# A change to a kernel

A Trainium2 kernel in raw Bass. Each change is traced through the code before it is run; then its result is given, and at the end why.

## The inputs

The reference program's inputs, by name, type and shape:

~~~text
L0_attn_x: float32 [4, 512, 128]
L0_attn_Wqa: float32 [128, 64]
L0_attn_Wqb: float32 [64, 128]
L0_attn_Wkva: float32 [128, 32]
L0_attn_Wkvb: float32 [32, 64]
L0_attn_Wout: float32 [128, 128]
L0_attn_bout: float32 [128]
L0_ffn_wi: float32 [512, 128]
L0_ffn_bi: float32 [512]
L0_ffn_wo: float32 [128, 512]
L0_ffn_bo: float32 [128]
L0_ffn_lora_A: float32 [8, 16, 128]
L0_ffn_lora_B: float32 [8, 512, 16]
L0_ffn_gate_w: float32 [8, 128]
L0_ffn_gate_b: float32 [8]
~~~

## The kernel

This version passes the check below. Parts that the changes do not touch are left out, as marked.

~~~python
from contextlib import ExitStack
import concourse.bass as bass
from concourse import mybir
ALU = mybir.AluOpType
ACT = mybir.ActivationFunctionType
AX = mybir.AxisListType
F32 = mybir.dt.float32
BF16 = mybir.dt.bfloat16
P = 128
LN_EPS = 1e-5
MASKED = -1e30
# ... lines 12 to 23 stand in the diff
    if k < 3:
        return 1, 2 * (k - 1), 2, 2 * P
# ... lines 26 to 34 left out
def bass_preln_attention_moe_lora(nc: bass.Bass, x, w_q, w_kv, w_big, rows, tables, y):
    B, _, T, E = x.shape
    S = T * P
    D = 8
    H = E // D
    G = 4
    HG = H // G
    HK = H + G
    QL = w_q.shape[0]
    KVL = w_kv.shape[0]
    NE = 8
    R = P // NE
    FC = 4
    QKV = (HK + G) * D
    SCALE = float(D) ** -0.5
    assert S == 512 and E == P and HG == 4 and T == 4
    with ExitStack() as ctx:
        def sb(name, shape, dt=F32):
            return ctx.enter_context(nc.sbuf_tensor(name, shape, dt))
        def sem(name):
            return ctx.enter_context(nc.semaphore(name))
# ... lines 56 to 68 left out
        tab_sb = sb("tab_sb", [P, 2 * T * D + NE])
        cos_t = tab_sb[:, 0:T * D].rearrange("p (t o d) -> p t o d", t=T, o=1)
        sin_t = tab_sb[:, T * D:2 * T * D].rearrange("p (t o d) -> p t o d", t=T, o=1)
# ... lines 72 to 75 left out
        ident_f = sb("ident_f", [P, P])
        ident_b = sb("ident_b", [P, P], BF16)
        mask_b = sb("mask_b", [P, HG, P], BF16)
        neg_half = sb("neg_half", [P, T])
        x_sb = sb("x_sb", [P, T, E])
        st1 = sb("st1", [P, T, 6])
        mv1 = sb("mv1", [P, T, 2])
        ve1 = sb("ve1", [P, T])
        rstd1 = sb("rstd1", [P, T])
        xn1 = sb("xn1", [P, T, E])
        xn1_t = sb("xn1_t", [P, S])
        raw = sb("raw", [P, T, QKV])
        rot_a = sb("rot_a", [P, T, HK, D])
        rot_b = sb("rot_b", [P, T, HK, D])
        rq = sb("rq", [P, T * H, D])
        rk = sb("rk", [P, T * G, D])
        rest_q = sb("rest_q", [P, T * H, D])
        rest_k = sb("rest_k", [P, T * G, D])
        q_parts = sb("q_parts", [P, T * H, SLOTS * D], BF16)
        k_parts = sb("k_parts", [P, T * G, 2, SLOTS * D], BF16)
        q_t = sb("q_t", [P, G, 2, S], BF16)
        k_t = sb("k_t", [P, G, 2, S], BF16)
        v_aug = sb("v_aug", [P, T, G, 32])
# ... lines 99 to 109 left out
        x1 = sb("x1", [P, T, E])
        st2 = sb("st2", [P, T, 6])
        mv2 = sb("mv2", [P, T, 2])
        ve2 = sb("ve2", [P, T])
        rstd2 = sb("rstd2", [P, T])
        xn2 = sb("xn2", [P, T, E])
        xn2_t = sb("xn2_t", [P, S])
        logit = sb("logit", [P, T, NE])
# ... lines 118 to 124 left out
        gate = sb("gate", [P, T])
        tie = sb("tie", [P, T, NE])
        tmax = sb("tmax", [P, T])
        hot1 = sb("hot1", [P, T, NE])
        hot2 = sb("hot2", [P, T, NE])
        hot_d = sb("hot_d", [P, T, NE])
        u1 = sb("u1", [P, T, NE, R])
        ud = sb("ud", [P, T, NE, R])
        u1_t = sb("u1_t", [P, S])
        ud_t = sb("ud_t", [P, S])
        relu1 = sb("relu1", [P, FC, S])
        hid = sb("hid", [P, FC, S])
        ffn = sb("ffn", [P, T, E])
        gated = sb("gated", [P, T, E])
        y_sb = sb("y_sb", [P, T, E])
        max_ps = ctx.enter_context(nc.psum_tensor("max_ps", [P, 2, S], F32))
        sc_ps = ctx.enter_context(nc.psum_tensor("sc_ps", [P, 2, S], F32))
        pv_ps = ctx.enter_context(nc.psum_tensor("pv_ps", [P, S], F32))
        a_ps = ctx.enter_context(nc.psum_tensor("a_ps", [P, S], F32))
# ... lines 144 to 154 stand in the diff
        const_done = sem("const_done")
        a_full = sem("a_full")
# ... lines 157 to 159 left out
        logit_read = sem("logit_read")
# ... lines 161 to 168 left out
        stats1 = sem("stats1")
        rstd1_done = sem("rstd1_done")
        xn1_done = sem("xn1_done")
        xn1t_done = sem("xn1t_done")
        raw_done = sem("raw_done")
        rope_done = sem("rope_done")
        v_done = sem("v_done")
        parts_done = sem("parts_done")
        qt_done = sem("qt_done")
        kt_done = sem("kt_done")
# ... lines 179 to 183 left out
        stats2 = sem("stats2")
        rstd2_done = sem("rstd2_done")
# ... lines 186 to 189 left out
        u_done = sem("u_done")
        ut_done = sem("ut_done")
        relu_done = sem("relu_done")
        hid_done = sem("hid_done")
        ffn_done = sem("ffn_done")
        y_done = sem("y_done")
        c_prep = sem("c_prep")
        c_max = sem("c_max")
        c_att = sem("c_att")
        c_ffn = sem("c_ffn")
        c_pool = sem("c_pool")
        c_pool2 = sem("c_pool2")
        HEAD_START = [(stats2, 1), (hid_done, FC), (ffn_done, 1), (y_done, 1), (y_out, 16)]
        block = ctx.enter_context(nc.Block())
        def a_jobs(first, last):
            jobs = []
            for g in range(G):
                if not (last and g >= 2):
# ... lines 208 to 219 stand in the diff
            if isinstance(b, int) and b < 0:
                return PRO_JOBS.index((name, g))
            if isinstance(b, int) and b == B:
                return (len(PRO_JOBS) + len(a_jobs(True, False)) + (B - 2) * len(a_jobs(False, False))
                        + len(a_jobs(False, True)))
            first, last = isinstance(b, int) and b == 0, isinstance(b, int) and b == B - 1
# ... lines 226 to 256 left out
        def f_previous(b, name):
# ... lines 258 to 262 left out
            if before[0] == "c":
                if before[-1] == "+":
# ... lines 265 to 271 stand in the diff
                eng.wait_ge(semaphore, value)
        def wait_apart(eng, semaphore, value):
# ... lines 274 to 285 stand in the diff
                wait_from(sp, xn1_done, b)
                sp.dma_start(x_sb[:, :, :], x[b]).then_inc(x_in, 16)
            def load_residual(b):
                wait_from(sp, bias_added, b)
                sp.dma_start(x_res[:, :, :], x[b]).then_inc(xres_in, 16)
            def max_rows(n, g):
                sp.wait_ge(maxt_done, n + 1)
                for c in range(2):
                    r = 64 * c + MAX_ROW
                    sp.dma_start(q_t[r:r + 3, g, :, :], max_t[3 * c:3 * c + 3, :, :]).then_inc(max_rows_in, 16)
            def store(b):
                sp.wait_ge(y_done, b + 2)
# ... lines 298 to 314 left out
            sp.wait_ge(y_out, 16 * (B + 1))
        @block.gpsimd
        def _(pool):
            n_setup = 0
            for semaphore, count in HEAD_START:
                pool.sem_inc(semaphore, count)
            def done(ins):
# ... lines 322 to 367 stand in the diff
                v = raw[:, :, HK * D:QKV].rearrange("p t (g d) -> p t g d", d=D)
                nc.gpsimd.tensor_copy(v_aug[:, :, g0:g1, 0:D], v[:, :, g0:g1, :]).then_inc(v_done, 1)
            def clear_later_keys(n, g, k):
# ... lines 371 to 377 left out
                    v = pr[:, u0:u1_, col:col + P]
                nc.gpsimd.affine_select(out=v, in_=v, compare_op=ALU.is_ge, fill=0.0, base=0,
# ... lines 380 to 399 stand in the diff
                    if g == 0 and not first:
                        add_out_bias(b - 1)
                    if g == 0 and not last:
                        rstd1_of(b + 1)
                    clear_later_keys(n, g, 0)
                    if g == 0 and not first:
# ... lines 406 to 423 stand in the diff
            with pool.Fori(1, B - 1) as b:
                step(b)
# ... lines 426 to 432 stand in the diff
                act.wait_ge(a_full, a_index(b, name, g) + 1)
            def xn1_t_copy(b, step):
                a_read(step, "xn1_t")
                nc.scalar.activation(xn1_t[:, :], a_ps[:, :], ACT.Copy).then_inc(xn1t_done, 1)
            def raw_copy(b, step, j):
                a_read(step, "qkv", j)
                if j == 0:
                    wait_from(act, rope_done, b)
                    wait_from(act, v_done, 2 * b)
                nc.scalar.activation(raw[:, 2 * j:2 * j + 2, :],
                                     a_ps[:, 0:2 * QKV].rearrange("p (t c) -> p t c", t=2), ACT.Copy)\
                  .then_inc(raw_done, 1)
            def k_t_copy(n, step, slot, g):
                a_read(step, "k_t", slot)
                wait_from(act, sc_full, EXP_UNITS * (n - 3))
                nc.scalar.activation(k_t[0:64, g, 0, :], a_bf[0:64, 0:S], ACT.Copy)
                nc.scalar.activation(k_t[64:P, g, 1, :], a_bf[64:P, 0:S], ACT.Copy).then_inc(kt_done, 1)
            def max_t_copy(n, step, slot):
                a_read(step, "max_t", slot)
                wait_from(act, max_rows_in, 32 * n)
                nc.scalar.activation(max_t[:, :, :], a_bf[0:6, :].rearrange("p (a q) -> p a q", a=2), ACT.Copy)\
                  .then_inc(maxt_done, 1)
# ... lines 455 to 464 left out
            def f_copy(b, name, out, ready):
                bank, k = f_use(b, name)
                act.wait_ge(f_full[bank], k + 1)
                nc.scalar.activation(out[:, :], f_ps[:, bank, :], ACT.Copy).then_inc(ready, 1)
            def router_exp(b):
                act.wait_ge(logit_done, b + 1)
                nc.scalar.activation(ex[:, :, :], logit[:, :, :], ACT.Exp).then_inc(ex_done, 1)
            def relu(b, c):
                bank, k = f_use(b, f"c{c}")
                act.wait_ge(f_full[bank], k + 1)
                act.wait_ge(hid_done, FC * (b + 1))
# ... lines 476 to 490 stand in the diff
            def step(b, first=False, last=False):
# ... lines 492 to 523 stand in the diff
            step(B - 1, last=True)
            o_copy(4 * B - 1)
            for g in range(G):
                for p in range(NPOS):
                    ffn_task(B - 1, g, p)
        @block.vector
        def _(dve):
            def norm_stats(xs, st, mv, chain, k, ready):
                for t in range(T):
                    last = nc.vector.bn_stats(st[:, t, :], xs[:, t, :])
                last.then_inc(chain, 1)
                wait_apart(dve, chain, k)
                for t in range(T):
                    last = nc.vector.bn_aggr(mv[:, t, :], st[:, t, :])
                last.then_inc(ready, 1)
            def normalise(xs, mv, rs, out, ready):
                for t in range(T):
                    last = nc.vector.tensor_scalar(out[:, t, :], xs[:, t, :], mv[:, t, 0:1], rs[:, t:t + 1],
# ... lines 542 to 594 stand in the diff
                nc.vector.tensor_copy(q_t[:, g, :, :].rearrange("p a q -> p (a q)"), a_bf[:, :])\
                  .then_inc(qt_done, 1)
            def max_unit(n, g, k):
                t, h0, nh, width = max_place(k)
                dve.wait_ge(max_full, MAX_UNITS * n + k + 1)
                if k == 0:
                    wait_from(dve, max_parts_done, n)
                src = max_ps[:, (g + k) % 2, 0:nh * width].rearrange("p (h k) -> p h k", h=nh)
                nc.vector.tensor_reduce(neg_max[:, t, h0:h0 + nh], src, AX.X, ALU.max, negate=True)\
                  .then_inc(max_done, 1)
            def split_max(n):
# ... lines 606 to 616 left out
            def normalise_att(n, b, step, slot, g):
# ... lines 618 to 623 left out
                nc.vector.tensor_tensor(att[:, :, HG * g:HG * g + HG, :], v[:, :, :, 0:D],
                                        rcp[:, :, :].rearrange("p t (h o) -> p t h o", o=1)
                                        .to_broadcast([P, T, HG, D]), ALU.mult).then_inc(att_done, 1)
            FFN_CHAIN = 14
            def residual(b):
                bank, k = f_use(b, "x1")
                dve.wait_ge(f_full[bank], k + 1)
                dve.wait_ge(bias_added, b + 1)
# ... lines 632 to 637 stand in the diff
                dve.wait_ge(rstd2_done, b + 1)
                normalise(x1, mv2, rstd2, xn2, xn2_done)
# ... lines 640 to 653 stand in the diff
                                            gate_b_row.rearrange("p (o e) -> p o e", o=1).to_broadcast([P, T, NE]),
                                            ALU.add).then_inc(logit_read, 1)
                    dve.wait_ge(logit_read, b + 1)
# ... lines 657 to 663 stand in the diff
                    nc.vector.reciprocal(ersum[:, :], esum[:, :])
# ... lines 665 to 689 stand in the diff
                nc.vector.scalar_tensor_tensor(out=hid[:, c, :], in0=f_ps[:, bank, :], scalar=neg_bi[:, c:c + 1],
                                               in1=relu1[:, c, :], op0=ALU.max, op1=ALU.add).then_inc(hid_done, 1)
# ... lines 692 to 754 stand in the diff
            step(B - 1, last=True)
            normalise_att(4 * B - 1, B - 1, B, 0, 3)
            for g in range(G):
# ... lines 758 to 760 left out
        def _(pe):
            def a_write(step, name, g=0):
                wait_from(pe, *a_previous(step, name, g))
            def xn1_transpose(b, step):
                a_write(step, "xn1_t")
                pe.wait_ge(xn1_done, b + 1)
                for t in range(T):
                    last = nc.tensor.transpose(a_ps[:, t * P:(t + 1) * P], xn1[:, t, :], ident_f[:, :])
                last.then_inc(a_full, 1)
            def project(b, step, j):
                a_write(step, "qkv", j)
                pe.wait_ge(xn1t_done, b + 1)
                for i in range(2):
                    t = 2 * j + i
                    last = nc.tensor.matmul(a_ps[:, i * QKV:(i + 1) * QKV], xn1_t[:, t * P:(t + 1) * P], wqkv[:, :],
                                            start=True, stop=True)
                last.then_inc(a_full, 1)
# ... lines 778 to 786 left out
            def k_transpose(b, step, slot, g):
                a_write(step, "k_t", slot)
                for t in range(T):
                    last = nc.tensor.transpose(a_bf[:, t * P:(t + 1) * P],
                                               k_parts[:, t * G + g, :, :].rearrange("p e r -> p (e r)"), ident_b[:, :])
                last.then_inc(a_full, 1)
# ... lines 793 to 845 left out
            def f_transpose(b, name, src, ready, value):
                bank = f_write(b, name)
                pe.wait_ge(ready, value)
                for t in range(T):
                    last = nc.tensor.transpose(f_ps[:, bank, t * P:(t + 1) * P], src(t), ident_f[:, :])
                last.then_inc(f_full[bank], 1)
# ... lines 852 to 858 left out
            def first_expert(b, c):
                bank = f_write(b, f"c{c}")
                nc.tensor.matmul(f_ps[:, bank, :], wi_t[:, c, :], xn2_t[:, :], start=True, stop=False, skip_group_check=True)
                pe.wait_ge(ut_done, 2 * b + 1)
                nc.tensor.matmul(f_ps[:, bank, :], lb_t[:, c, :], u1_t[:, :], start=False, stop=False,
                                 skip_group_check=True).then_inc(f_full[bank], 1)
            def second_expert(b, c):
                bank = f_write(b, f"c{c}+")
                pe.wait_ge(ut_done, 2 * b + 2)
                nc.tensor.matmul(f_ps[:, bank, :], lb_t[:, c, :], ud_t[:, :], start=False, stop=True,
                                 skip_group_check=True).then_inc(f_full[bank], 1)
            def down(b, t):
# ... lines 871 to 879 left out
            def ffn_task(b, g, p):
                if (g, p) == (0, 7):
# ... lines 882 to 929 stand in the diff
            nc.tensor.matmul(f_ps[:, 0, 0:P], wq_in[:, 0:P], wq_in[:, P:2 * P], start=True, stop=True)
# ... lines 931 to 951 stand in the diff
                step(b)
            step(B - 1, last=True)
            for k in range(T):
                weigh_values(4 * B - 1, B - 1, G - 1, k)
# ... lines 956 to 959 left out
def kernel(**inputs):
# ... lines 961 to 965 left out
    B, S, E = x.shape
    T = S // P
    G, D = 4, 8
    H = E // D
    NE, R, _ = w["L0_ffn_lora_A"].shape
# ... lines 971 to 1006 left out
~~~

## The check

Each version is built for the chip and then run in the instruction-level simulator with its race detector on. The run must end, and the outputs must be finite and agree with the reference within bounds. A version can fail by a data race, a semaphore race, a deadlock, NaN or inf, wrong values, a read of memory that it has not written, or a refusal by the build. The simulator fills memory that was never written with NaN and refuses most reads of bytes that still belong to an earlier tile.

## Change 1, to the kernel above

~~~diff
--- before.py
+++ after.py
@@ -12,12 +12,19 @@
 SLOTS = 8
 MAX_ROW = 48
 NPOS = 11
-MAX_AT = [(0, 1), (2, 3), (4,), (5, 6), (7,), (8, 9), (10,), (), (), (), ()]
 MAX_UNITS = 11
 EXP_UNITS = 10
-RELU_AT = [(2, 1), (2, 3), (2, 7), (2, 9)]
-HIDDEN_AT = [(2, 4), (2, 6), (2, 10), (3, 1)]
-SETUP = 13
+MAX_LEAD = 5
+FIRST_AT = [(2, 7), (2, 8), (3, 0), (3, 1)]
+RELU_AT = [(2, 7), (2, 8), (3, 0), (3, 1)]
+SECOND_AT = [(2, 9), (2, 10), (3, 3), (3, 4)]
+HIDDEN_AT = [(2, 10), (3, 0), (3, 4), (3, 5)]
+DOWN_AT = [(3, 6), (3, 7), (3, 8), (3, 9)]
+SETUP = 9
+def max_at(n, g, p):
+    if p < MAX_UNITS - MAX_LEAD:
+        return n + 1, (g + 1) % 4, p + MAX_LEAD
+    return n + 2, (g + 2) % 4, p - (MAX_UNITS - MAX_LEAD)
 def max_place(k):
     if k == 0:
         return 0, 0, 4, P
@@ -144,11 +151,13 @@
         f_ps = ctx.enter_context(nc.psum_tensor("f_ps", [P, 2, S], F32))
         a_bf = a_ps[:, :].bitcast(BF16)
         small_in = sem("small_in")
+        tab_in = sem("tab_in")
         big_in = sem("big_in")
         x_in = sem("x_in")
         xres_in = sem("xres_in")
         y_out = sem("y_out")
         setup = sem("setup")
+        cleared = sem("cleared")
         wqkv_ps = sem("wqkv_ps")
         wqkv_done = sem("wqkv_done")
         const_ps = sem("const_ps")
@@ -208,12 +217,10 @@
                     jobs += [("q_t", g), ("k_t", g)]
                 if not (first and g == 0):
                     jobs.append(("out_t", g))
-                if g == 0 and not last:
-                    jobs += [("xn1_t", 0), ("qkv", 0)]
                 if not (last and g == 3):
                     jobs.append(("max_t", g))
                 if g == 0 and not last:
-                    jobs.append(("qkv", 1))
+                    jobs += [("xn1_t", 0), ("qkv", 0), ("qkv", 1)]
             return jobs
         PRO_JOBS = [("xn1_t", 0), ("qkv", 0), ("qkv", 1), ("q_t", 0), ("k_t", 0), ("q_t", 1), ("k_t", 1), ("max_t", 0)]
         def a_index(b, name, g=0):
@@ -265,7 +272,7 @@
                     return hid_done, FC * (b + 1) + int(before[1]) + 1
                 return relu_done, FC * b + int(before[1]) + 1
             return {"att_t": (att_t_done, b + 1), "x1": (x1_done, b + 1), "xn2_t": (xn2t_done, b + 1),
-                    "u": (u_done, b + 1), "logit": (logit_read, b + 1), "u1_t": (ut_done, 2 * b + 1),
+                    "u": (u_done, 2 * b + 2), "logit": (logit_read, b + 1), "u1_t": (ut_done, 2 * b + 1),
                     "ud_t": (ut_done, 2 * b + 2), "ffn": (ffn_done, b + 2)}[before]
         def wait_from(eng, semaphore, value):
             if not (isinstance(value, int) and value <= 0):
@@ -274,12 +281,21 @@
             eng.wait_ge(semaphore, value)
             if not isinstance(value, int):
                 eng.sem_inc(passed, 1)
+        def rotation():
+            both = raw[:, :, 0:HK * D].rearrange("p t (h d) -> p t h d", d=D)
+            h = D // 2
+            return both, [(rot_a[:, :, :, :], both, cos_t.to_broadcast([P, T, HK, D]))], [
+                (rot_b[:, :, :, 0:h], both[:, :, :, h:D], sin_t[:, :, :, 0:h].to_broadcast([P, T, HK, h])),
+                (rot_b[:, :, :, h:D], both[:, :, :, 0:h], sin_t[:, :, :, h:D].to_broadcast([P, T, HK, h]))]
+        def rotation_sums():
+            return [(rq[:, :, :].rearrange("p (t h) d -> p t h d", t=T), rot_a[:, :, 0:H, :], rot_b[:, :, 0:H, :]),
+                    (rk[:, :, :].rearrange("p (t h) d -> p t h d", t=T), rot_a[:, :, H:HK, :], rot_b[:, :, H:HK, :])]
         @block.sync
         def _(sp):
             sp.dma_start(x_sb[:, :, :], x[0]).then_inc(x_in, 16)
             sp.dma_start(wq_in[:, :], w_q).then_inc(small_in, 16)
             sp.dma_start(wkv_in[:, :], w_kv).then_inc(small_in, 16)
-            sp.dma_start(tab_sb[:, :], tables).then_inc(big_in, 16)
+            sp.dma_start(tab_sb[:, :], tables).then_inc(tab_in, 16)
             sp.dma_start(wbig[:, :], w_big).then_inc(big_in, 16)
             sp.dma_start(row_sb[:, :], rows.to_broadcast([P, 2 * E + NE])).then_inc(big_in, 16)
             def load_x(b):
@@ -322,46 +338,36 @@
                 nonlocal n_setup
                 ins.then_inc(setup, 1)
                 n_setup += 1
-            done(nc.gpsimd.memset(ident_f[:, :], 0.0))
-            done(nc.gpsimd.memset(ident_b[:, :], 0.0))
-            done(nc.gpsimd.memset(mask_b[:, :, :], 0.0))
+            for m in (ident_f, ident_b, mask_b):
+                done(nc.gpsimd.memset(m[:], 0.0))
             done(nc.gpsimd.memset(neg_half[:, :], -0.5))
-            done(nc.gpsimd.memset(q_parts[:, :, :], 0.0))
-            done(nc.gpsimd.memset(k_parts[:, :, :, :], 0.0))
-            done(nc.gpsimd.memset(k_t[:, :, :, :], 0.0))
-            done(nc.gpsimd.memset(v_aug[:, :, :, :], 0.0))
-            pool.wait_ge(setup, n_setup)
+            pool.wait_ge(setup, 4)
             for m in (ident_f, ident_b):
                 done(nc.gpsimd.affine_select(out=m[:, :], in_=m[:, :], compare_op=ALU.not_equal, fill=1.0,
                                              base=0, pattern=[[-1, P]], channel_multiplier=1))
             done(nc.gpsimd.affine_select(out=mask_b[:, :, :], in_=mask_b[:, :, :], compare_op=ALU.is_ge, fill=MASKED,
                                          base=0, pattern=[[0, HG], [-1, P]], channel_multiplier=1))
-            done(nc.gpsimd.memset(k_parts[:, :, :, MAX_ROW:MAX_ROW + 3], 1.0))
+            done(nc.gpsimd.memset(v_aug[:, :, :, D + 1:32], 0.0))
             done(nc.gpsimd.memset(v_aug[:, :, :, D:D + 1], 1.0))
-            pool.wait_ge(setup, n_setup)
-            assert n_setup == SETUP
             def rstd(stats, n, var, ve, out, chain, k, ready):
                 wait_apart(pool, stats, n)
                 nc.gpsimd.tensor_scalar(ve[:, :], var[:, :, 1], LN_EPS, None, ALU.add).then_inc(chain, 1)
                 pool.wait_ge(chain, k)
                 nc.gpsimd.tensor_tensor(out[:, :], ve[:, :], neg_half[:, :], ALU.pow).then_inc(ready, 1)
             def rstd1_of(b):
-                rstd(stats1, b + 1, mv1, ve1, rstd1, c_pool, 2 * b + 1, rstd1_done)
-            def rope(b):
+                rstd(stats1, b + 1, mv1, ve1, rstd1, c_pool, 2 * b if not isinstance(b, int) or b else 1, rstd1_done)
+            def rotate_products(b):
                 pool.wait_ge(raw_done, 2 * b + 2)
-                wait_from(pool, parts_done, b)
-                both = raw[:, :, 0:HK * D].rearrange("p t (h d) -> p t h d", d=D)
-                nc.gpsimd.tensor_tensor(rot_a[:, :, :, :], both, cos_t.to_broadcast([P, T, HK, D]), ALU.mult)
-                h = D // 2
-                nc.gpsimd.tensor_tensor(rot_b[:, :, :, 0:h], both[:, :, :, h:D],
-                                        sin_t[:, :, :, 0:h].to_broadcast([P, T, HK, h]), ALU.mult)
-                nc.gpsimd.tensor_tensor(rot_b[:, :, :, h:D], both[:, :, :, 0:h],
-                                        sin_t[:, :, :, h:D].to_broadcast([P, T, HK, h]), ALU.mult).then_inc(c_pool, 1)
-                pool.wait_ge(c_pool, 2 * b + 2)
-                nc.gpsimd.tensor_tensor(rq[:, :, :].rearrange("p (t h) d -> p t h d", t=T), rot_a[:, :, 0:H, :],
-                                        rot_b[:, :, 0:H, :], ALU.add)
-                nc.gpsimd.tensor_tensor(rk[:, :, :].rearrange("p (t h) d -> p t h d", t=T), rot_a[:, :, H:HK, :],
-                                        rot_b[:, :, H:HK, :], ALU.add).then_inc(rope_done, 1)
+                both, a_ops, b_ops = rotation()
+                for out, in0, in1 in a_ops + b_ops:
+                    last = nc.gpsimd.tensor_tensor(out, in0, in1, ALU.mult)
+                last.then_inc(c_pool, 1)
+            def rotate_sums(b):
+                pool.wait_ge(c_pool, 2 * b + 1)
+                pool.wait_ge(parts_done, b)
+                for out, in0, in1 in rotation_sums():
+                    last = nc.gpsimd.tensor_tensor(out, in0, in1, ALU.add)
+                last.then_inc(rope_done, 1)
             def values(b, g0, g1):
                 wait_from(pool, pv_full, 4 * b + g1 - 4)
                 wait_apart(pool, raw_done, 2 * b + 2)
@@ -380,20 +386,13 @@
                                         pattern=[[0, 4], [1, P]], channel_multiplier=-1).then_inc(masked, 1)
             def add_out_bias(b):
                 pool.wait_ge(xres_in, 16 * (b + 1))
+                pool.wait_ge(big_in, 32)
                 pool.wait_ge(stats2, b + 1)
                 nc.gpsimd.tensor_tensor(x_bias[:, :, :], x_res[:, :, :],
                                         bout_row.rearrange("p (o d) -> p o d", o=1).to_broadcast([P, T, E]),
                                         ALU.add).then_inc(bias_added, 1)
-            def finish(b):
-                pool.wait_ge(ffn_done, b + 2)
-                nc.gpsimd.tensor_tensor(gated[:, :, :], ffn[:, :, :],
-                                        gate[:, :].rearrange("p (t o) -> p t o", o=1).to_broadcast([P, T, E]),
-                                        ALU.mult).then_inc(c_pool2, 1)
-                pool.wait_ge(c_pool2, 2 * b + 2)
-                pool.wait_ge(y_out, 16 * (b + 1))
-                nc.gpsimd.tensor_tensor(y_sb[:, :, :], gated[:, :, :], x1[:, :, :], ALU.add).then_inc(y_done, 1)
             def rstd2_of(b):
-                rstd(stats2, b + 2, mv2, ve2, rstd2, c_pool2, 2 * b + 1, rstd2_done)
+                rstd(stats2, b + 2, mv2, ve2, rstd2, c_pool2, b + 1, rstd2_done)
             def step(b, first=False, last=False):
                 for g in range(G):
                     n = 4 * b + g
@@ -406,18 +405,16 @@
                         values(b, 3, 4)
                     clear_later_keys(n, g, 1)
                     clear_later_keys(n, g, 2)
-                    clear_later_keys(n, g, 3)
+                    if g == 0 and not last:
+                        rotate_products(b + 1)
                     if g == 0 and not first:
                         rstd2_of(b - 1)
+                    clear_later_keys(n, g, 3)
                     if g == 0 and not last:
-                        rope(b + 1)
+                        rotate_sums(b + 1)
                     if g == 3 and not last:
                         values(b + 1, 0, 3)
-                    if g == 3 and not first:
-                        finish(b - 1)
-            pool.wait_ge(big_in, 48)
             rstd1_of(0)
-            rope(0)
             values(0, 0, 3)
             values(0, 3, 4)
             step(0, first=True)
@@ -426,7 +423,6 @@
             step(B - 1, last=True)
             add_out_bias(B - 1)
             rstd2_of(B - 1)
-            finish(B - 1)
         @block.scalar
         def _(act):
             def a_read(b, name, g=0):
@@ -476,15 +472,15 @@
                 nc.scalar.activation(relu1[:, c, :], f_ps[:, bank, :], ACT.Relu, bias=bi[:, c:c + 1])\
                   .then_inc(relu_done, 1)
             def ffn_task(b, g, p):
-                if (g, p) == (0, 7):
+                if (g, p) == (0, 8):
                     f_copy(b, "att_t", att_t, att_t_done)
-                if (g, p) == (1, 2):
+                if (g, p) == (1, 6):
                     f_copy(b, "xn2_t", xn2_t, xn2t_done)
-                if (g, p) == (1, 4):
+                if (g, p) == (1, 9):
                     router_exp(b)
-                if (g, p) == (1, 9):
+                if (g, p) == (2, 5):
                     f_copy(b, "u1_t", u1_t, ut_done)
-                if (g, p) == (1, 10):
+                if (g, p) == (2, 6):
                     f_copy(b, "ud_t", ud_t, ut_done)
                 if (g, p) in RELU_AT:
                     relu(b, RELU_AT.index((g, p)))
@@ -492,32 +488,33 @@
                 for g in range(G):
                     n = 4 * b + g
                     for p in range(NPOS):
+                        if p == 8 and not (last and g == 3):
+                            max_t_copy(n + 1, b, g)
                         if p < EXP_UNITS:
                             exp_unit(n, g, p)
-                        if p == 1 and not (last and g >= 2):
-                            k_t_copy(n + 2, b, g, (g + 2) % G)
                         if p == 4 and not (first and g == 0):
                             o_copy(n - 1)
-                        if p == 6 and g == 0 and not last:
-                            xn1_t_copy(b + 1, b)
-                        if p == 7 and g == 0 and not last:
-                            raw_copy(b + 1, b, 0)
-                        if p == 8 and not (last and g == 3):
-                            max_t_copy(n + 1, b, g)
-                        if p == 9 and g == 0 and not last:
-                            raw_copy(b + 1, b, 1)
+                        if p == 4 and not (last and g >= 2):
+                            k_t_copy(n + 2, b, g, (g + 2) % G)
+                        if g == 0 and not last:
+                            if p == 8:
+                                xn1_t_copy(b + 1, b)
+                            if p == 9:
+                                raw_copy(b + 1, b, 0)
+                            if p == 10:
+                                raw_copy(b + 1, b, 1)
                         if not first:
                             ffn_task(b - 1, g, p)
-            act.wait_ge(big_in, 48)
             act.wait_ge(wqkv_ps, 1)
             nc.scalar.activation(wqkv[:, :], f_ps[:, 0, 0:QKV], ACT.Copy).then_inc(wqkv_done, 1)
-            act.wait_ge(setup, SETUP)
+            act.wait_ge(cleared, 1)
             xn1_t_copy(0, -1)
             raw_copy(0, -1, 0)
             raw_copy(0, -1, 1)
             k_t_copy(0, -1, 0, 0)
             k_t_copy(1, -1, 1, 1)
             max_t_copy(0, -1, 0)
+            act.wait_ge(big_in, 32)
             step(0, first=True)
             with act.Fori(1, B - 1) as b:
                 step(b)
@@ -542,53 +539,67 @@
                                                    ALU.subtract, ALU.mult)
                 last.then_inc(ready, 1)
             PREP_CHAIN = 7
+            def prep_count(b):
+                return PREP_CHAIN * b + 1
             def stats1_of(b):
                 dve.wait_ge(x_in, 16 * (b + 1))
-                norm_stats(x_sb, st1, mv1, c_prep, PREP_CHAIN * b + 1, stats1)
+                norm_stats(x_sb, st1, mv1, c_prep, 1 if isinstance(b, int) and b == 0 else prep_count(b) + 1, stats1)
             def normalise1(b):
                 dve.wait_ge(rstd1_done, b + 1)
                 wait_from(dve, xn1t_done, b)
                 normalise(x_sb, mv1, rstd1, xn1, xn1_done)
-            def split(src, rest, parts_of, chain, k):
-                h_out, m_out, l_out, h_one, m_one = parts_of
-                nc.vector.tensor_copy(*h_out).then_inc(chain, 1)
-                dve.wait_ge(chain, k + 1)
-                nc.vector.tensor_tensor(rest, src, h_one, ALU.subtract).then_inc(chain, 1)
-                dve.wait_ge(chain, k + 2)
-                nc.vector.tensor_copy(*m_out).then_inc(chain, 1)
-                dve.wait_ge(chain, k + 3)
-                return nc.vector.tensor_tensor(l_out, rest, m_one, ALU.subtract)
-            def split_q(b):
-                dve.wait_ge(rope_done, b + 1)
-                wait_from(dve, qt_done, 4 * b)
+            def rotate_first():
+                dve.wait_ge(raw_done, 2)
+                dve.wait_ge(tab_in, 16)
+                both, a_ops, b_ops = rotation()
+                for out, in0, in1 in a_ops + b_ops:
+                    last = nc.vector.tensor_tensor(out, in0, in1, ALU.mult)
+                last.then_inc(c_prep, 1)
+                dve.wait_ge(c_prep, 2)
+                for out, in0, in1 in rotation_sums():
+                    last = nc.vector.tensor_tensor(out, in0, in1, ALU.add)
+                last.then_inc(rope_done, 1)
+            def split_q(b, stage):
                 s = q_parts[:, :, :].rearrange("p r (s d) -> p r s d", d=D)
-                n = T * H
-                q3 = rq[:, :, :].rearrange("p r (o d) -> p r o d", o=1)
-                r3 = rest_q[:, :, :].rearrange("p r (o d) -> p r o d", o=1)
-                split(rq[:, :, :], rest_q[:, :, :],
-                      ((s[:, :, 0:3, :], q3.to_broadcast([P, n, 3, D])),
-                       (s[:, :, 3:6:2, :], r3.to_broadcast([P, n, 2, D])),
-                       s[:, :, 4, :], s[:, :, 0, :], s[:, :, 3, :]), c_prep, PREP_CHAIN * b + 1)
-            def split_k(b):
-                wait_from(dve, kt_done, 4 * b)
-                n = T * G
+                k = prep_count(b) + 1
+                if stage == 0:
+                    dve.wait_ge(rope_done, b + 1)
+                    wait_from(dve, qt_done, 4 * b)
+                    nc.vector.tensor_copy(s[:, :, 0:3, :], rq[:, :, :].rearrange("p r (o d) -> p r o d", o=1)
+                                          .to_broadcast([P, T * H, 3, D])).then_inc(c_prep, 1)
+                if stage == 1:
+                    dve.wait_ge(c_prep, k + 1)
+                    nc.vector.tensor_tensor(rest_q[:, :, :], rq[:, :, :], s[:, :, 0, :], ALU.subtract).then_inc(c_prep, 1)
+                if stage == 2:
+                    dve.wait_ge(c_prep, k + 2)
+                    nc.vector.tensor_copy(s[:, :, 3:6:2, :], rest_q[:, :, :].rearrange("p r (o d) -> p r o d", o=1)
+                                          .to_broadcast([P, T * H, 2, D])).then_inc(c_prep, 1)
+                if stage == 3:
+                    dve.wait_ge(c_prep, k + 3)
+                    nc.vector.tensor_tensor(s[:, :, 4, :], rest_q[:, :, :], s[:, :, 3, :], ALU.subtract)
+            def split_k(b, stage):
                 s = k_parts[:, :, :, :].rearrange("p r e (s d) -> p r e s d", d=D)
-                k3 = rk[:, :, :].rearrange("p r (o d) -> p r o d", o=1)
-                r3 = rest_k[:, :, :].rearrange("p r (o d) -> p r o d", o=1)
-                k = PREP_CHAIN * b + 4
-                for e in range(2):
-                    last = nc.vector.tensor_copy(s[:, :, e, 2:5, :], k3.to_broadcast([P, n, 3, D]))
-                last.then_inc(c_prep, 1)
-                dve.wait_ge(c_prep, k + 1)
-                nc.vector.tensor_tensor(rest_k[:, :, :], rk[:, :, :], s[:, :, 0, 2, :], ALU.subtract).then_inc(c_prep, 1)
-                dve.wait_ge(c_prep, k + 2)
-                for e in range(2):
-                    last = nc.vector.tensor_copy(s[:, :, e, 0:6:5, :], r3.to_broadcast([P, n, 2, D]))
-                last.then_inc(c_prep, 1)
-                dve.wait_ge(c_prep, k + 3)
-                for e in range(2):
-                    last = nc.vector.tensor_tensor(s[:, :, e, 1, :], rest_k[:, :, :], s[:, :, e, 0, :], ALU.subtract)
-                last.then_inc(parts_done, 1)
+                k = prep_count(b) + 4
+                if stage == 0:
+                    wait_from(dve, kt_done, 4 * b)
+                    for e in range(2):
+                        last = nc.vector.tensor_copy(s[:, :, e, 2:5, :], rk[:, :, :].rearrange("p r (o d) -> p r o d", o=1)
+                                                     .to_broadcast([P, T * G, 3, D]))
+                    last.then_inc(c_prep, 1)
+                if stage == 1:
+                    dve.wait_ge(c_prep, k + 1)
+                    nc.vector.tensor_tensor(rest_k[:, :, :], rk[:, :, :], s[:, :, 0, 2, :], ALU.subtract).then_inc(c_prep, 1)
+                if stage == 2:
+                    dve.wait_ge(c_prep, k + 2)
+                    for e in range(2):
+                        last = nc.vector.tensor_copy(s[:, :, e, 0:6:5, :], rest_k[:, :, :].rearrange("p r (o d) -> p r o d", o=1)
+                                                     .to_broadcast([P, T * G, 2, D]))
+                    last.then_inc(c_prep, 1)
+                if stage == 3:
+                    dve.wait_ge(c_prep, k + 3)
+                    for e in range(2):
+                        last = nc.vector.tensor_tensor(s[:, :, e, 1, :], rest_k[:, :, :], s[:, :, e, 0, :], ALU.subtract)
+                    last.then_inc(parts_done, 1)
             def q_t_copy(n, step, slot, g):
                 dve.wait_ge(a_full, a_index(step, "q_t", slot) + 1)
                 wait_from(dve, sc_full, EXP_UNITS * (n - 3))
@@ -632,6 +643,7 @@
                 dve.wait_ge(y_done, b + 1)
                 nc.vector.tensor_tensor(x1[:, :, :], f_ps[:, bank, :].rearrange("p (t d) -> p t d", t=T),
                                         x_bias[:, :, :], ALU.add).then_inc(x1_done, 1)
+            def stats2_of(b):
                 dve.wait_ge(x1_done, b + 1)
                 norm_stats(x1, st2, mv2, c_ffn, FFN_CHAIN * b + 1, stats2)
             def normalise2(b):
@@ -640,14 +652,14 @@
             def over(a):
                 return a[:, :].rearrange("p (t o) -> p t o", o=1).to_broadcast([P, T, NE])
             def router(b, stage):
-                chain = FFN_CHAIN * b + stage
+                linked = FFN_CHAIN * b + 1 + (0, 1, 5, 9, 13, 13)[stage]
                 def link(ins):
-                    nonlocal chain
+                    nonlocal linked
                     ins.then_inc(c_ffn, 1)
-                    chain = chain + 1
-                    dve.wait_ge(c_ffn, chain)
+                    linked = linked + 1
+                    dve.wait_ge(c_ffn, linked)
                 rank = rank_row.rearrange("p (o e) -> p o e", o=1).to_broadcast([P, T, NE])
-                if stage == 1:
+                if stage == 0:
                     bank, k = f_use(b, "logit")
                     dve.wait_ge(f_full[bank], k + 1)
                     nc.vector.tensor_tensor(logit[:, :, :], f_ps[:, bank, 0:T * NE].rearrange("p (t e) -> p t e", t=T),
@@ -657,7 +669,7 @@
                     link(nc.vector.tensor_reduce(lmax[:, :], logit[:, :, :], AX.X, ALU.max))
                     nc.vector.tensor_tensor(logit[:, :, :], logit[:, :, :], over(lmax), ALU.subtract)\
                       .then_inc(logit_done, 1)
-                if stage == 2:
+                if stage == 1:
                     dve.wait_ge(ex_done, b + 1)
                     nc.vector.tensor_reduce(esum[:, :], ex[:, :, :], AX.X, ALU.add)
                     link(nc.vector.tensor_reduce(top1[:, :], ex[:, :, :], AX.X, ALU.max))
@@ -665,25 +677,26 @@
                     link(nc.vector.tensor_tensor(tie[:, :, :], ex[:, :, :], over(top1), ALU.is_equal))
                     link(nc.vector.tensor_tensor(tie[:, :, :], tie[:, :, :], rank, ALU.mult))
                     link(nc.vector.tensor_reduce(tmax[:, :], tie[:, :, :], AX.X, ALU.max))
+                if stage == 2:
                     link(nc.vector.tensor_tensor(hot1[:, :, :], tie[:, :, :], over(tmax), ALU.is_equal))
                     link(nc.vector.scalar_tensor_tensor(out=ex[:, :, :], in0=hot1[:, :, :], scalar=-2.0,
                                                         in1=ex[:, :, :], op0=ALU.mult, op1=ALU.add))
                     link(nc.vector.tensor_reduce(top2[:, :], ex[:, :, :], AX.X, ALU.max))
                     link(nc.vector.tensor_tensor(tie[:, :, :], ex[:, :, :], over(top2), ALU.is_equal))
+                if stage == 3:
                     nc.vector.tensor_tensor(tsum[:, :], top1[:, :], top2[:, :], ALU.add)
                     link(nc.vector.tensor_tensor(tie[:, :, :], tie[:, :, :], rank, ALU.mult))
                     link(nc.vector.tensor_reduce(tmax[:, :], tie[:, :, :], AX.X, ALU.max))
-                    dve.wait_ge(y_done, b + 1)
                     nc.vector.tensor_tensor(gate[:, :], tsum[:, :], ersum[:, :], ALU.mult)
                     link(nc.vector.tensor_tensor(hot2[:, :, :], tie[:, :, :], over(tmax), ALU.is_equal))
                     link(nc.vector.tensor_tensor(hot_d[:, :, :], hot2[:, :, :], hot1[:, :, :], ALU.subtract))
+                if stage >= 4:
                     bank, k = f_use(b, "u")
                     dve.wait_ge(f_full[bank], k + 1)
-                    u = f_ps[:, bank, :].rearrange("p (t e r) -> p t e r", t=T, e=NE)
-                    for hot, out in ((hot1, u1), (hot_d, ud)):
-                        last = nc.vector.tensor_tensor(out[:, :, :, :], u, hot[:, :, :].rearrange("p t (e o) -> p t e o", o=1)
-                                                       .to_broadcast([P, T, NE, R]), ALU.mult)
-                    last.then_inc(u_done, 1)
+                    out, hot = ((u1, hot1), (ud, hot_d))[stage - 4]
+                    nc.vector.tensor_tensor(out[:, :, :, :], f_ps[:, bank, :].rearrange("p (t e r) -> p t e r", t=T, e=NE),
+                                            hot[:, :, :].rearrange("p t (e o) -> p t e o", o=1)
+                                            .to_broadcast([P, T, NE, R]), ALU.mult).then_inc(u_done, 1)
             def hidden(b, c):
                 bank, k = f_use(b, f"c{c}+")
                 dve.wait_ge(f_full[bank], k + 1)
@@ -692,63 +705,79 @@
             def ffn_out(b):
                 bank, k = f_use(b, "ffn")
                 dve.wait_ge(f_full[bank], k + 1)
-                dve.wait_ge(y_done, b + 1)
                 nc.vector.tensor_tensor(ffn[:, :, :], f_ps[:, bank, :].rearrange("p (t d) -> p t d", t=T),
                                         out_const[:, :].rearrange("p (o d) -> p o d", o=1).to_broadcast([P, T, E]),
                                         ALU.add).then_inc(ffn_done, 1)
+                dve.wait_ge(ffn_done, b + 2)
+                dve.wait_ge(y_out, 16 * (b + 1))
+                for t in range(T):
+                    last = nc.vector.scalar_tensor_tensor(out=y_sb[:, t, :], in0=ffn[:, t, :], scalar=gate[:, t:t + 1],
+                                                          in1=x1[:, t, :], op0=ALU.mult, op1=ALU.add)
+                last.then_inc(y_done, 1)
             def ffn_task(b, g, p):
-                if (g, p) == (0, 9):
+                if (g, p) == (0, 10):
                     residual(b)
                 if (g, p) == (1, 0):
+                    stats2_of(b)
+                if (g, p) == (1, 4):
                     normalise2(b)
-                if (g, p) == (1, 4):
-                    router(b, 1)
-                if (g, p) == (1, 7):
-                    router(b, 2)
+                if (g, p) in ROUTER_AT:
+                    router(b, ROUTER_AT.index((g, p)))
                 if (g, p) in HIDDEN_AT:
                     hidden(b, HIDDEN_AT.index((g, p)))
-                if (g, p) == (3, 7):
+                if (g, p) == (3, 10):
                     ffn_out(b)
             def step(b, first=False, last=False):
                 for g in range(G):
                     n = 4 * b + g
                     for p in range(NPOS):
-                        if not (last and g == 3):
-                            for k in MAX_AT[p]:
-                                max_unit(n + 1, (g + 1) % G, k)
-                        if p == 0 and not (last and g >= 2):
+                        if p == 6 and not (last and g == 3):
+                            split_max(n + 1)
+                        m, place, k = max_at(n, g, p)
+                        if not (last and (g == 3 or g == 2 and k < MAX_LEAD)):
+                            max_unit(m, place, k)
+                        if p == 1 and not (last and g >= 2):
                             q_t_copy(n + 2, b, g, (g + 2) % G)
-                        if g == 0 and not last:
-                            if p == 2:
+                        if p == 6 and not (first and g == 0):
+                            normalise_att(n - 1, b if g else b - 1, b, g, (g - 1) % G)
+                        if not last:
+                            if (g, p) == (0, 2):
                                 stats1_of(b + 1)
-                            if p == 4:
+                            if (g, p) == (0, 5):
                                 normalise1(b + 1)
-                        if p == 5 and not (first and g == 0):
-                            normalise_att(n - 1, b if g else b - 1, b, g, (g - 1) % G)
-                        if p == 7 and not (last and g == 3):
-                            split_max(n + 1)
-                        if g == 1 and not last:
-                            if p == 9:
-                                split_q(b + 1)
-                            if p == 10:
-                                split_k(b + 1)
+                            if (g, p) in SPLIT_Q_AT:
+                                split_q(b + 1, SPLIT_Q_AT.index((g, p)))
+                            if (g, p) in SPLIT_K_AT:
+                                split_k(b + 1, SPLIT_K_AT.index((g, p)))
                         if not first:
                             ffn_task(b - 1, g, p)
-            dve.wait_ge(setup, SETUP)
-            dve.wait_ge(big_in, 48)
+            ROUTER_AT = [(1, 8), (1, 10), (2, 1), (2, 2), (2, 3), (2, 4)]
+            SPLIT_Q_AT = [(1, 7), (1, 8), (1, 9), (1, 10)]
+            SPLIT_K_AT = [(1, 7), (1, 8), (1, 9), (1, 10)]
+            stats1_of(0)
+            nc.vector.memset(q_parts[:, :, MAX_ROW:], 0.0)
+            nc.vector.memset(k_parts[:, :, :, MAX_ROW:MAX_ROW + 3], 1.0)
+            nc.vector.memset(k_parts[:, :, :, MAX_ROW + 3:], 0.0)
+            nc.vector.memset(k_t[64:P, :, 0, :].bitcast(F32), 0.0)
+            nc.vector.memset(k_t[0:64, :, 1, :].bitcast(F32), 0.0).then_inc(cleared, 1)
+            normalise1(0)
+            rotate_first()
+            for stage in range(4):
+                split_q(0, stage)
+                split_k(0, stage)
+            q_t_copy(0, -1, 0, 0)
+            for k in range(MAX_UNITS):
+                max_unit(0, 0, k)
+                if k == 1:
+                    q_t_copy(1, -1, 1, 1)
+            split_max(0)
+            for k in range(MAX_LEAD):
+                max_unit(1, 1, k)
+            dve.wait_ge(big_in, 32)
             nc.vector.tensor_scalar(neg_bi[:, :], bi, -1.0, None, ALU.mult)
-            stats1_of(0)
-            normalise1(0)
             dve.wait_ge(const_ps, 1)
             nc.vector.scalar_tensor_tensor(out=out_const[:, :], in0=bo_row, scalar=2.0, in1=f_ps[:, 1, 0:E],
                                            op0=ALU.mult, op1=ALU.add).then_inc(const_done, 1)
-            split_q(0)
-            split_k(0)
-            q_t_copy(0, -1, 0, 0)
-            q_t_copy(1, -1, 1, 1)
-            for k in range(MAX_UNITS):
-                max_unit(0, 0, k)
-            split_max(0)
             step(0, first=True)
             with dve.Fori(1, B - 1) as b:
                 step(b)
@@ -882,48 +911,48 @@
                     f_transpose(b, "att_t", lambda t: att[:, t, :, :].rearrange("p h d -> p (h d)"), att_done, 4 * (b + 1))
                 if (g, p) == (0, 9):
                     token_major(b, "x1", att_t, wout, P, att_t_done, b + 1)
-                if (g, p) == (1, 2):
+                if (g, p) == (1, 5):
                     f_transpose(b, "xn2_t", lambda t: xn2[:, t, :], xn2_done, b + 1)
-                if (g, p) == (1, 4):
+                if (g, p) == (1, 7):
                     token_major(b, "logit", xn2_t, gate_t, NE, xn2t_done, b + 1)
                     token_major(b, "u", xn2_t, la_t, P, xn2t_done, b + 1)
-                if (g, p) == (1, 9):
-                    f_transpose(b, "u1_t", lambda t: u1[:, t, :, :].rearrange("p e r -> p (e r)"), u_done, b + 1)
-                if (g, p) == (1, 10):
-                    f_transpose(b, "ud_t", lambda t: ud[:, t, :, :].rearrange("p e r -> p (e r)"), u_done, b + 1)
-                if (g, p) in RELU_AT:
-                    first_expert(b, RELU_AT.index((g, p)))
-                if (g, p) in HIDDEN_AT:
-                    second_expert(b, HIDDEN_AT.index((g, p)))
-                if g == 3 and 3 <= p < 3 + T:
-                    down(b, p - 3)
+                if (g, p) == (2, 5):
+                    f_transpose(b, "u1_t", lambda t: u1[:, t, :, :].rearrange("p e r -> p (e r)"), u_done, 2 * b + 1)
+                if (g, p) == (2, 6):
+                    f_transpose(b, "ud_t", lambda t: ud[:, t, :, :].rearrange("p e r -> p (e r)"), u_done, 2 * b + 2)
+                if (g, p) in FIRST_AT:
+                    first_expert(b, FIRST_AT.index((g, p)))
+                if (g, p) in SECOND_AT:
+                    second_expert(b, SECOND_AT.index((g, p)))
+                if (g, p) in DOWN_AT:
+                    down(b, DOWN_AT.index((g, p)))
             def step(b, first=False, last=False):
                 for g in range(G):
                     n = 4 * b + g
                     for p in range(NPOS):
-                        if not (last and g == 3):
-                            for k in MAX_AT[p]:
-                                max_unit(n + 1, (g + 1) % G, k)
+                        m, place, k = max_at(n, g, p)
+                        if not (last and (g == 3 or g == 2 and k < MAX_LEAD)):
+                            max_unit(m, place, k)
                         if p < EXP_UNITS:
                             exp_unit(n, g, p)
                         if p < T and not (first and g == 0):
                             weigh_values(n - 1, b if g else b - 1, (g - 1) % G, p)
                         if not (last and g >= 2):
-                            if p == 0:
+                            if p == 1:
                                 q_transpose(b + (g >= 2), b, g, (g + 2) % G)
-                            if p == 1:
+                            if p == 3:
                                 k_transpose(b + (g >= 2), b, g, (g + 2) % G)
-                        if g == 0 and not last:
-                            if p == 6:
-                                xn1_transpose(b + 1, b)
-                            if p == 7:
-                                project(b + 1, b, 0)
                         if p == 5 and not (first and g == 0):
                             out_transpose(n - 1, b, g)
-                        if p == 8 and not (last and g == 3):
+                        if p == 7 and not (last and g == 3):
                             max_transpose(n + 1, b, g)
-                        if p == 9 and g == 0 and not last:
-                            project(b + 1, b, 1)
+                        if g == 0 and not last:
+                            if p == 8:
+                                xn1_transpose(b + 1, b)
+                            if p == 9:
+                                project(b + 1, b, 0)
+                            if p == 10:
+                                project(b + 1, b, 1)
                         if not first:
                             ffn_task(b - 1, g, p)
             pe.wait_ge(small_in, 32)
@@ -931,21 +960,27 @@
             nc.tensor.matmul(f_ps[:, 0, P:QKV], wkv_in[:, 0:P], wkv_in[:, P:P + QKV - P], start=True, stop=True)\
               .then_inc(wqkv_ps, 1)
             pe.wait_ge(setup, SETUP)
-            pe.wait_ge(big_in, 48)
+            pe.wait_ge(cleared, 1)
+            xn1_transpose(0, -1)
+            pe.wait_ge(wqkv_done, 1)
+            project(0, -1, 0)
+            project(0, -1, 1)
+            q_transpose(0, -1, 0, 0)
+            k_transpose(0, -1, 0, 0)
+            for k in range(MAX_UNITS):
+                max_unit(0, 0, k)
+                if k == 1:
+                    q_transpose(0, -1, 1, 1)
+                if k == 4:
+                    k_transpose(0, -1, 1, 1)
+            max_transpose(0, -1, 0)
+            for k in range(MAX_LEAD):
+                max_unit(1, 1, k)
+            pe.wait_ge(big_in, 32)
             for c in range(FC):
                 last = nc.tensor.matmul(f_ps[:, 1, 0:E], bi[:, c:c + 1].to_broadcast([P, P]), wo_t[:, c, :],
                                         start=c == 0, stop=c == FC - 1)
             last.then_inc(const_ps, 1)
-            xn1_transpose(0, -1)
-            pe.wait_ge(wqkv_done, 1)
-            project(0, -1, 0)
-            project(0, -1, 1)
-            for g in range(2):
-                q_transpose(0, -1, g, g)
-                k_transpose(0, -1, g, g)
-            for k in range(MAX_UNITS):
-                max_unit(0, 0, k)
-            max_transpose(0, -1, 0)
             pe.wait_ge(const_done, 1)
             step(0, first=True)
             with pe.Fori(1, B - 1) as b:
~~~

### Trace

1. Hunks in order.
   - Constants: position tables change, `MAX_LEAD = 5`, `SETUP = 9`, new `max_at`.
   - Semaphores: `tab_in` and `cleared` are new. `a_jobs` puts `max_t` before `xn1_t`, `qkv 0`, `qkv 1`.
   - `f_previous`: "u" now needs `u_done` at `2 * b + 2`.
   - `rotation` and `rotation_sums` are shared helpers; tables are loaded under `tab_in`.
   - Pool: fewer memsets; `rope` splits into `rotate_products` and `rotate_sums`; `finish` goes; `c_pool` and `c_pool2` are renumbered.
   - Scalar engine: tasks move; `cleared` replaces `setup`; `big_in` waits are 32.
   - Vector engine: `prep_count`, `rotate_first`, staged `split_q` and `split_k` on `c_prep`, staged `router` on `c_ffn`, the `y_sb` sum in `ffn_out`, a new prologue.
   - Tensor engine: reordered positions and prologue, `max_unit` led by five.

2. Setup count. Four memsets (`ident_f`, `ident_b`, `mask_b`, `neg_half`), two identity selects, one mask select and two `v_aug` memsets give 4+2+1+2 = 9, equal to `SETUP`. `pool.wait_ge(setup, 4)` stands before the in-place selects and before `rstd1_of(0)` reads `neg_half`. The `v_aug` memsets cover columns 9 to 31 and 8, while `values` writes 0 to 7, so the three are disjoint.

3. Are `q_parts` and `k_parts` wholly written without the old memsets? Rows are 64 wide. `split_q` writes slots 0-2, 3 and 5, and 4, which is columns 0 to 47; the memset from `MAX_ROW` covers 48 to 63. `split_k` writes 2-4, 0 and 5, and 1; memsets cover 48-50 and 51-63. Every byte has a writer and the memsets overlap no split write. The `k_t` halves not written by `k_t_copy` (partitions 64 on of index 0, 0-63 of index 1) are cleared, and `cleared` announces that.

4. `c_pool`. `rstd1_of(0)` raises it to 1 and waits 1. In step 0, `rstd1_of(1)` raises it to 2 and waits `2 * b` = 2; `rotate_products(1)` raises it to 3 and `rotate_sums(1)` waits 3. For batch 2 the values are 4 and 5. Each trip adds two, so the numbers hold. `c_pool2` now has one increment per batch, from `rstd2_of`, matching `b + 1`.

5. `c_ffn`. One from `norm_stats`, then 1+4+4+4 links in stages 0 to 3, is 14 = `FFN_CHAIN`. The offsets (0, 1, 5, 9, 13, 13) on top of 14b+1 give each stage its true starting count, and the stages run in order at (1,8) to (2,4).

6. `c_prep`, per batch. `stats1_of` adds 1, `split_q` adds 1 in each of stages 0, 1, 2, and `split_k` likewise: 7 = `PREP_CHAIN`. `rotate_first` adds one more, once only; `prep_count(b)` = 7b+1 carries it. The sums agree, but does the order within a batch agree with each wait?

7. The prologue on the vector engine's queue, with `c_prep` starting at 0:
   - `stats1_of(0)`: the `bn_stats` group raises it to 1; wait 1 passes.
   - `rotate_first`: products raise it to 2; `dve.wait_ge(c_prep, 2)` passes.
   - Then `for stage in range(4): split_q(0, stage)` followed by `split_k(0, stage)`.
   - For `split_q`, `k = prep_count(b) + 1` = 2. For `split_k`, `k = prep_count(b) + 4` = 5.

8. Stage 0: `split_q` raises `c_prep` to 3 and `split_k` raises it to 4. Stage 1: `split_q` waits `k + 1` = 3, which is met, and its subtract raises the count to 5. Then `split_k` stage 1 executes `dve.wait_ge(c_prep, k + 1)`, that is 6. Only five increments have been issued: statistics, rotation, q0, k0, q1.

9. Could the sixth come from elsewhere? The next increment in program order is `split_q(0, 2)`, which stands behind this wait on the same in-order queue. In the printed lines every increment of `c_prep` is on the vector engine: the chain in `stats1_of`, `rotate_first` and the two splits. `rstd1_of` uses `c_pool`, `rstd2_of` uses `c_pool2`, and the router uses `c_ffn`. Of the left-out regions, `split_max` and `normalise_att` are unchanged, and are first called after this point (`split_max(0)` follows the loop), so they cannot feed it. The old constants also total exactly 7 per batch without any other contributor.

10. The numbers `prep_count(b) + 4` fit a schedule in which `split_q` has finished all three of its increments first: 2+3 = 5, then k0 makes 6. Interleaving by stage moves q2 behind the wait. The steady-state positions repeat this, since `SPLIT_Q_AT` and `SPLIT_K_AT` are both (1,7) to (1,10): for b = 1 the count is 9 before the splits, 12 after q0, k0, q1, while `split_k` stage 1 waits 8+4+1 = 13. It never gets that far.

11. Does the vector engine reach this point? `x_in` 16 comes from the first load; `normalise1(0)` needs `rstd1_done` 1, which the pool queue gives after `stats1`; the tensor engine's `xn1_transpose` needs `setup` 9, `cleared` 1 and `xn1_done`; the projections need `wqkv_done`, whose copy waits only on `wqkv_ps`; `raw_done` reaches 2 and `tab_in` 16. None of these waits on a later vector instruction.

12. Is there an earlier race up to there? `rotate_first` waits `raw_done` 2 and `tab_in` 16 before its reads; its sums wait `c_prep` 2. `split_q` waits `rope_done` 1 before reading `rq`, and `split_k` stage 0, later on that queue, reads `rk`, whose write is the instruction carrying the `rope_done` increment. The same-queue read-after-write hazard that the Trainium skill's Vector engine page describes is thus covered by a semaphore. `values(0, ...)` reads `raw` after `raw_done` 2 and writes only `v_aug`. No unordered pair appears in this prefix.

13. Later places, briefly. `max_at` gives 5 to 10 of the next place for p = 0 to 5 and 0 to 4 of the one after for p = 6 to 10, and both engines use the same order. `ffn_out` waits `ffn_done` b+2 after its own add (head start 1) and `y_out` before writing `y_sb`. Neither shows a fault, and neither is reached.

14. Weighing: the wait for 6 against a maximum of 5 holds on every schedule and comes in the prologue, before any attention work. `parts_done` stays 0, so the output of the first batch is never produced and the other engines starve behind the vector queue. The forecast is a run that cannot end.

Verdict before the run: it deadlocks (chance of passing: 3 in 100).

### Result

The version deadlocked.

~~~text
DeadlockException: Deadlock detected!
simulate(): machine quiescent with 55 timeline(s) still parked — deadlock:
  core 0 I-1075: parked on SemWait { wait: SyncWait { sync_type: semaphore, id: 153, ant_name: Some("c_prep"), wait_mode: sem_ge_imm, wait_value: Some(6), wait_reg: None }, receive_overhead_ns: 7 }
  core 0 I-175: parked on SemWait { wait: SyncWait { sync_type: semaphore, id: 126, ant_name: Some("stats1"), wait_mode: sem_ge_imm, wait_value: Some(2), wait_reg: None }, receive_overhead_ns: 35 }
[cut]
~~~

## Trying a fix

Steps 8 to 10 already found this: I-1075, parked on `c_prep` for 6, is stage 1 of `split_k(0, 1)`, with only five increments before it. The `stats1` wait for 2 is the pool's, in `rstd1_of(1)`, starved behind it. Both splits must count in interleaved order.

~~~diff
--- before.py
+++ after.py
@@ -572,13 +572,13 @@
                     nc.vector.tensor_tensor(rest_q[:, :, :], rq[:, :, :], s[:, :, 0, :], ALU.subtract).then_inc(c_prep, 1)
                 if stage == 2:
-                    dve.wait_ge(c_prep, k + 2)
+                    dve.wait_ge(c_prep, k + 3)
                     nc.vector.tensor_copy(s[:, :, 3:6:2, :], rest_q[:, :, :].rearrange("p r (o d) -> p r o d", o=1)
                                           .to_broadcast([P, T * H, 2, D])).then_inc(c_prep, 1)
                 if stage == 3:
-                    dve.wait_ge(c_prep, k + 3)
+                    dve.wait_ge(c_prep, k + 5)
                     nc.vector.tensor_tensor(s[:, :, 4, :], rest_q[:, :, :], s[:, :, 3, :], ALU.subtract)
             def split_k(b, stage):
                 s = k_parts[:, :, :, :].rearrange("p r e (s d) -> p r e s d", d=D)
-                k = prep_count(b) + 4
+                k = prep_count(b) + 2
                 if stage == 0:
                     wait_from(dve, kt_done, 4 * b)
@@ -591,5 +591,5 @@
                     nc.vector.tensor_tensor(rest_k[:, :, :], rk[:, :, :], s[:, :, 0, 2, :], ALU.subtract).then_inc(c_prep, 1)
                 if stage == 2:
-                    dve.wait_ge(c_prep, k + 2)
+                    dve.wait_ge(c_prep, k + 3)
                     for e in range(2):
                         last = nc.vector.tensor_copy(s[:, :, e, 0:6:5, :], rest_k[:, :, :].rearrange("p r (o d) -> p r o d", o=1)
@@ -597,5 +597,5 @@
                     last.then_inc(c_prep, 1)
                 if stage == 3:
-                    dve.wait_ge(c_prep, k + 3)
+                    dve.wait_ge(c_prep, k + 5)
                     for e in range(2):
                         last = nc.vector.tensor_tensor(s[:, :, e, 1, :], rest_k[:, :, :], s[:, :, e, 0, :], ALU.subtract)
~~~

In batch 0 the increments q0, k0, q1, k1, q2, k2 bring `c_prep` to 3 through 8. The patched waits are 3, 5, 7 for `split_q` and 4, 6, 8 for `split_k`, each reached by its own producer. The total of seven per batch stays, so `stats1_of` still fits. The loop repeats the order. The risk is a second fault in the moved positions or left-out lines, which the deadlock hid; the printed counts show none. Chance of passing: 82 in 100.

The patched version passed the check.

The pass confirms that the interleaved counts end the deadlock and that the check finds no second fault behind it; the splits of later batches take their waits from the same formulas. It does not test the two `split_q` edits apart from the new `split_k` base, and the patched version was not run on a chip. The patch cures the fault: stage order, positions and seven increments per batch stay, each wait names its own producer's count, and nothing is given up. The printed lines show no other place to mend.

## Why change 1 failed

A wait needs its value from increments issued ahead of it on its own queue, or from elsewhere; this rule follows from the code. In the earlier kernel `split_q` ran whole before `split_k`, so the split waits counted in issue order.

Renumbering `split_k` alone would have left a latent hole (not run): in batch 0 `split_q` stage 2 waited `k + 2` = 4, which k0 reaches before q1 has written `rest_q`.

A chip would hang too: the Trainium skill's PSUM page calls VectorE's queue strict FIFO, and its page on debugging hangs names unsatisfiable waits as a cause.

The trace in hindsight. Step 8 decided it, with step 9 ruling out another source. Step 6 had shown that the totals agree at 7 and turned to order, which is where the fault lay.

One sentence of step 9 is false: the next increment of `c_prep` in program order is not that of `split_q(0, 2)` but `split_k` stage 1's own subtract, the sixth, which stands directly behind its own wait. The conclusion is unchanged.

The result supports step 11: the vector queue did reach the wait. Step 9 rested partly on left-out lines of `split_max` and `normalise_att`; the message agrees with its reading. The trace did not mention the early wait of `split_q` stage 2 described above. The trace named no second fault, and the passing run shows none.

To carry over. When two chained sequences that count on one semaphore are interleaved by stage, recount every wait from the new issue order: an unchanged total per batch does not show that each wait's value is reached ahead of it, or by its own producer.
